# A change to a kernel

A Trainium2 kernel in raw Bass. Each change is traced through the code before it is run; then its result is given, and at the end why.

## The inputs

From the reference program:

~~~python
kernel_name = 'mk_lm_tower_d1_tok_ids2048_r4_aa84c8'
~~~

The reference program's inputs, by name, type and shape:

~~~text
x: int32 [8, 1024]
L0_tok_frequencies: float32 [50257, 64]
L0_tok_phases: float32 [50257, 64]
L0_tok_amplitudes: float32 [50257, 64]
L0_tok_W_proj: float32 [512, 128]
L0_tok_b_proj: float32 [512]
L0_tok_token_bias: float32 [50257, 512]
L0_attn_q_w: float32 [512, 512]
L0_attn_q_b: float32 [512]
L0_attn_k_w: float32 [512, 512]
L0_attn_k_b: float32 [512]
L0_attn_v_w: float32 [512, 512]
L0_attn_v_b: float32 [512]
L0_attn_o_w: float32 [512, 512]
L0_attn_o_b: float32 [512]
L0_ffn_gate_w: float32 [32, 512]
L0_ffn_bias: float32 [32]
L0_ffn_w_gate: float32 [32, 256, 512]
L0_ffn_w_up: float32 [32, 256, 512]
L0_ffn_w_down: float32 [32, 512, 256]
L0_ffn_sg: float32 [256, 512]
L0_ffn_su: float32 [256, 512]
L0_ffn_sd: float32 [512, 256]
~~~

## The kernel

This version passes the check below. Parts that the changes do not touch are left out, as marked.

~~~python
from contextlib import ExitStack
import concourse.bass as bass
from concourse import mybir
F32 = mybir.dt.float32
BF16 = mybir.dt.bfloat16
I32 = mybir.dt.int32
U32 = mybir.dt.uint32
ALU = mybir.AluOpType
ACT = mybir.ActivationFunctionType
AXX = mybir.AxisListType.X
EXP_LN_TABLES = "natural_log_exp_and_others"
P = 128
NB, T = 8, 1024
D = 512
DC = D // P
NF = 64
H, HD = 16, 32
G = H * HD // P
HG = H // G
NT = T // P
E, TOPK, INNER, CAP = 32, 6, 256, 192
MC = INNER // P
HALF = T // 2
SCALE = HD ** -0.5
ROUTED_SCALE = 1.5
LIMIT = 10.0
EPS = 1e-5
NROW = NF * 3 + D
XROW = D + 1 + E
TOKENS = NB * T
SLOT_T = CAP // 2
NEG = -1e30
def wait_from_1(eng, sem, value):
    if isinstance(value, int) and value <= 0:
        return
    eng.wait_ge(sem, value)
def wait_apart(eng, sem, value, passed):
    wait_from_1(eng, sem, value)
    eng.sem_inc(passed, 1)
class Chain:
    def __init__(self, eng, sem, before):
        self.eng, self.sem, self.before, self.n = eng, sem, before, 0
    def done(self, instruction):
        instruction.then_inc(self.sem, 1)
        self.n += 1
    def wait(self):
        wait_from_1(self.eng, self.sem, self.before + self.n)
    def wait_apart(self, passed):
        wait_apart(self.eng, self.sem, self.before + self.n, passed)
TWO_PI = 6.283185307179586
ROUND = 12582912.0
# ... lines 52 to 54 left out
PI_BELOW = 3.1415925
def embed(nc, io, dram):
    with ExitStack() as ctx:
        def sb(name, shape, dt=F32):
            return ctx.enter_context(nc.sbuf_tensor("e_" + name, shape, dt))
        def sem(name):
            return ctx.enter_context(nc.semaphore("e_" + name))
# ... lines 62 to 89 left out
        ps_wave = [ctx.enter_context(nc.psum_tensor(f"e_ps_wave{p}", [P, 512], F32)) for p in range(2)]
        ps_hid = [ctx.enter_context(nc.psum_tensor(f"e_ps_hid{p}", [P, 512], F32)) for p in range(2)]
        ps_tr = [ctx.enter_context(nc.psum_tensor(f"e_ps_tr{p}", [P, 512], F32)) for p in range(2)]
# ... lines 93 to 116 left out
        DVE_STEPS = 8 + 2 * NT + 1
        N_CONSTS = 9
        TWO = 2
# ... lines 120 to 157 left out
            def gather(pair, p):
                b = pair * 2 + p
                pool.wait_ge(rows_free[p], pair + 1)
                nc.gpsimd.tensor_copy(index[:, p, :], index_all[:, bass.ds(b * NT, NT)]).then_inc(index_done, 1)
                wait_apart(pool, index_done, b + 1, passed)
                for t in range(NT):
                    nc.gpsimd.indirect_dma_start(
                        rows[p][:, t, :], None, io["table"],
                        bass.IndirectOffsetOnAxis(ap=index[:, p, t:t + 1], axis=0)).then_inc(rows_in[p], 16)
            def add_output_bias(pair, p):
                b = pair * 2 + p
                for t in range(NT):
                    pool.wait_ge(normed_done, NT * b + t + 1)
                    nc.gpsimd.tensor_tensor(hidden[p][:, t, :], hidden[p][:, t, :], b_out[:],
                                            ALU.add).then_inc(residual_done, 1)
# ... lines 173 to 239 left out
        def _(act):
            act.sem_inc(waves_t_done, 1)
            act.sem_inc(normed_t_done, TWO)
            with act.Fori(0, NB // 2) as pair:
                for p in range(2):
# ... lines 245 to 250 left out
                    for q in range(2):
                        act.wait_ge(wave_ps_full, 2 * b + q + 1 + TWO)
                        nc.scalar.activation(waves_t[:, 4 * q:4 * q + 4, :],
                                             ps_wave[q][:].rearrange("p (t m) -> p t m", t=4),
                                             ACT.Identity).then_inc(waves_t_done, 1)
                    act.wait_ge(variance_done, b + 1)
                    nc.scalar.activation(deviation[:], deviation[:], ACT.Sqrt, bias=eps[:]).then_inc(deviation_done, 1)
                    act.wait_ge(normed_out[p], 16 * pair + 16)
                    for t in range(NT):
                        act.wait_ge(tr_ps_full, NT * b + t + 5)
                        nc.scalar.activation(normed_t[p][:, :, t * P:(t + 1) * P],
                                             ps_tr[t % 2][:].rearrange("p (c m) -> p c m", c=DC),
                                             ACT.Identity).then_inc(normed_t_done, 1)
        @block.tensor
        def _(pe):
# ... lines 266 to 297 left out
ITEMS = [(half, j, h) for half in range(2) for j in range(NT * (half + 1) // 2) for h in range(HG)]
N_ITEMS = len(ITEMS)
HALF_ITEMS = HG * NT // 2
LAG = 2
N_GROUPS = N_ITEMS // HG
HALF_GROUPS = HALF_ITEMS // HG
FINAL = G * NB
SOFT_LEAST = 2.0 ** -62
N_PROBS = HG + LAG
PIECES = HALF // P
ROWS = [(i, h, c) for i in range(NT) for h in range(HG) for c in range(1 + (i >= NT // 2))]
FIRST_LATE_ROW = HG * NT // 2
ROWS_FROM, ROWS_TO = 8, 41
MAX_SLOT = 43
N_ROW_USES = len(ROWS) + 2
PROJECTIONS = [("q", 0), ("k", 0), ("q", 1), ("k", 1), ("v", 0), ("v", 1)]
N_PROJ = len(PROJECTIONS)
QUARTERS = 4
Q_SLOTS = 11
# ... lines 317 to 331 left out
        first = 2 if tail else 0
# ... lines 333 to 339 left out
PER_QUARTER = 2 + 2 + 1 + MC + 2 + 1
assert PER_QUARTER * QUARTERS % 2 == 0 and N_PROJ % 2 == 0
def attend(nc, io, dram):
    with ExitStack() as ctx:
        def sb(name, shape, dt=F32):
            return ctx.enter_context(nc.sbuf_tensor("a_" + name, shape, dt))
        def ps(name):
            return ctx.enter_context(nc.psum_tensor("a_" + name, [P, 512], F32))
        def sem(name):
            return ctx.enter_context(nc.semaphore("a_" + name))
# ... lines 350 to 360 left out
        decay = sb("decay", [P, T])
        S2 = 2 * HD + 5
        q_first, k_first = ([sb(f"{n}_first{p}", [P, HG, T], BF16) for p in range(2)] for n in "qk")
        q_second, k_second = ([sb(f"{n}_second{p}", [P, HG, T], BF16) for p in range(2)] for n in "qk")
        normed_t = sb("normed_t", [P, DC, T])
        values = [sb(f"values{p}", [P, NT, HG // 2, 3, HD]) for p in range(2)]
        probs = [sb(f"probs{k}", [P, HALF]) for k in range(N_PROBS)]
        attn_t = sb("attn_t", [P, G, T])
        exact = [sb(f"exact{p}", [P, HALF]) for p in range(2)]
        hi, mid, lo = ([sb(f"{n}{p}", [P, HALF], BF16) for p in range(2)] for n in ("hi", "mid", "lo"))
        row_max = sb("row_max", [P, NT, HG, 2])
        max_cols = sb("max_cols", [P, NT, HG], BF16)
        max_rows = sb("max_rows", [P, T], BF16)
        unused = max_rows.rearrange("p (k t) -> p k t", k=2)
        sum_inv = sb("sum_inv", [P, HALF])
        hidden = [sb(f"hidden{j}", [P, D]) for j in range(2)]
        rows = [sb(f"rows{p}", [P, 2, XROW]) for p in range(2)]
# ... lines 378 to 395 left out
        ps_rows = [ps(f"ps_rows{k}") for k in range(2)]
        ps_scores = [ps(f"ps_scores{k}") for k in range(2)]
        ps_heads = [ps(f"ps_heads{k}") for k in range(2)]
        ps_dense = [ps(f"ps_dense{k}") for k in range(2)]
        consts_in, consts_made = sem("consts_in"), sem("consts_made")
        normed_in = sem("normed_in")
        dense_full = [sem(f"dense_full{k}") for k in range(2)]
        dense_free = [sem(f"dense_free{k}") for k in range(2)]
        hi_done, rest_done, mid_done, lo_done = (sem(n) for n in ("hi_done", "rest_done", "mid_done", "lo_done"))
        q_parts_out, k_parts_out = sem("q_parts_out"), sem("k_parts_out")
        stacks_in = [sem(f"stacks_in{k}") for k in range(2)]
        rows_full, rows_done, max_done, max_rows_in = (
            sem(n) for n in ("rows_full", "rows_done", "max_done", "max_rows_in"))
        scores_full, exp_done, attn_added = (
            sem(n) for n in ("scores_full", "exp_done", "attn_added"))
        heads_taken, sums_inverted, heads_done = sem("heads_taken"), sem("sums_inverted"), sem("heads_done")
        hidden_in = [sem(f"hidden_in{j}") for j in range(2)]
        out_stored = [sem(f"out_stored{j}") for j in range(2)]
        tail_step = sem("tail_step")
        var_done, rstd_log, rstd_guessed, normed_done = (
            sem(n) for n in ("var_done", "rstd_log", "rstd_guessed", "normed_done"))
        gate_e_done, inner_done = sem("gate_e_done"), sem("inner_done")
        minus_abs_done, soft_e_done, soft_ln_done, soft_done, root_log, root_guessed = (
            sem(n) for n in ("minus_abs_done", "soft_e_done", "soft_ln_done", "soft_done", "root_log", "root_guessed"))
        counted, placed, scattered, rows_free = (sem(n) for n in ("counted", "placed", "scattered", "rows_free"))
        passed = sem("passed")
        consts = [(q_w, "q_w"), (k_w, "k_w"), (v_w, "v_w"), (o_w, "o_w"), (sg, "sg"), (su, "su"), (sd, "sd"),
                  (router_w, "router_w"), (q_b, "q_b"), (k_b, "k_b"), (router_b, "router_b"),
                  (ident, "c_ident"), (experts_row, "c_experts"), (token, "c_token"), (decay, "c_decay")]
        before_f = probs[0][:, 0:P]
        query_rows_f = attn_t[2 * HD:S2, 0, :]
        key_rows_f = attn_t[2 * HD:S2, 1, :]
        N_CONSTS = len(consts) + 3
        N_MADE = 3
        FREE = 16
        PART_READS = 16 * 6
        SCATTERS = 16 * 2 * TOPK
        TAIL_STEPS = 47
        def dense_before(s, tails, n):
            return N_PROJ // 2 * (s + 1) + PER_QUARTER * QUARTERS // 2 * tails + n // 2
        def shape(n):
            half, j, h = ITEMS[n]
            i0 = max(half * HALF, j * P)
            return half, j, h, i0, (half + 1) * HALF - i0
        def row_items(n):
            k = N_ROWS_PER(n), N_ROWS_PER(n + 1)
            return range(*k)
        def N_ROWS_PER(n):
            return min(max(n - ROWS_FROM, 0), ROWS_TO - ROWS_FROM) * len(ROWS) // (ROWS_TO - ROWS_FROM)
        def row_shape(k):
            i, h, c = ROWS[k]
            return i, h, c, c * HALF, min((i + 1) * P, (c + 1) * HALF) - c * HALF
        def number_of(uses, kind, arg):
            return next(n for slot in uses for k, a, n in slot if (k, a) == (kind, arg))
        block = ctx.enter_context(nc.Block())
        @block.sync
        def _(sp):
# ... lines 453 to 460 left out
            def load_normed(b):
                sp.dma_start(normed_t[:], dram["normed_t"][b]).then_inc(normed_in, 16)
            def write_parts(s, p, k):
                cols = slice(k // 2 * HALF, (k // 2 + 1) * HALF)
                parts, order, done = ((dram["q_parts"], (mid, hi, lo), q_parts_out) if k % 2 == 0 else
                                      (dram["k_parts"], (lo, hi, mid, hi), k_parts_out))
                wait_apart(sp, stacks_in[k // 2], PART_READS * (s - 1), passed)
                wait_from_1(sp, lo_done, 4 * s + k + 1)
                for n, src in enumerate(order):
                    sp.dma_start(parts[p, :, n, :, cols], src[k % 2][:]).then_inc(done, 16)
            def read_stacks(s, p, k):
                cols = slice(k // 2 * HALF, (k // 2 + 1) * HALF)
                if k % 2 == 0:
                    src = dram["q_parts"][p].rearrange("h n d t -> (n d) h t")
                    wait_apart(sp, q_parts_out, 16 * 3 * (2 * s + k // 2 + 1), passed)
                    moves = ((q_first, 0, 0), (q_first, 2 * HD, 0), (q_second, 0, HD))
                else:
                    src = dram["k_parts"][p].rearrange("h n d t -> (n d) h t")
# ... lines 479 to 481 left out
                for dst, to, at in moves:
                    sp.dma_start(dst[p][to:to + 2 * HD, :, cols], src[at:at + 2 * HD, :, cols]).then_inc(stacks_in[k // 2], 16)
            def stacks(s, p):
                write_parts(s, p, 0)
                write_parts(s, p, 1)
                for k in (2, 3):
                    read_stacks(s, p, k - 2)
                    write_parts(s, p, k)
                read_stacks(s, p, 2)
                read_stacks(s, p, 3)
            def move_maxima(s, p):
                wait_from_1(sp, rows_done, N_ROW_USES * (s + 1))
                for h in range(HG):
                    sp.dma_start(k_second[p][2 * HD:2 * HD + 1, h, :],
                                 max_rows[h:h + 1, :]).then_inc(max_rows_in, 16)
            def load_hidden(b, q, j):
                wait_from_1(sp, out_stored[j], FREE + 16 * (QUARTERS * b + q))
                rows_of = slice((2 * q + j) * P, (2 * q + j + 1) * P)
                sp.dma_start(hidden[j][:], dram["hidden"][b, rows_of, :]).then_inc(hidden_in[j], 16)
            def store_out(s, b, q, j, uses):
                n = number_of(uses, "down", (q, j))
                sp.wait_ge(dense_free[n % 2], dense_before(s, b, n) + 1)
                rows_of = slice((2 * q + j) * P, (2 * q + j + 1) * P)
                sp.dma_start(out_rows[b, rows_of, :], hidden[j][:]).then_inc(out_stored[j], 16)
            def tail(s, b, q, uses):
                for j in range(2):
                    store_out(s, b, q, j, uses)
                if q + 1 < QUARTERS:
                    for j in range(2):
                        load_hidden(b, q + 1, j)
            def step(s, g, p, b=None, last=False, tail_b=None):
                uses = plan(not last, tail_b is not None)
                if tail_b is not None:
                    for j in range(2):
                        load_hidden(tail_b, 0, j)
                if not last:
                    stacks(s + 1, 1 - p)
                if g == 2 and b is not None:
                    sp.wait_ge(dense_full[1], dense_before(s, b, 0) + N_PROJ // 2)
                    load_normed(b + 1)
                if tail_b is not None:
                    for q in range(QUARTERS - 1):
                        tail(s, tail_b, q, uses)
                if not last:
                    move_maxima(s + 1, 1 - p)
                if tail_b is not None:
                    tail(s, tail_b, QUARTERS - 1, uses)
# ... lines 529 to 546 left out
        def _(pool):
# ... lines 548 to 554 left out
            def split(s, k):
                pool.wait_ge(hi_done, 4 * s + k + 1)
                wait_from_1(pool, mid_done, 4 * s + k)
                wait_from_1(pool, lo_done, 4 * s + k)
                nc.gpsimd.tensor_tensor(exact[k % 2][:], exact[k % 2][:], hi[k % 2][:], ALU.subtract).then_inc(rest_done, 1)
                pool.wait_ge(mid_done, 4 * s + k + 1)
                nc.gpsimd.tensor_tensor(lo[k % 2][:], exact[k % 2][:], mid[k % 2][:], ALU.subtract).then_inc(lo_done, 1)
            def scatter(b, q):
                wait_apart(pool, placed, QUARTERS * b + q + 1, passed)
                for j in range(2):
                    for k in range(TOPK):
                        nc.gpsimd.indirect_dma_start(
                            slot_rows, bass.IndirectOffsetOnAxis(ap=place_i[q % 2][:, j, k:k + 1], axis=0), rows[q % 2][:, j, :],
                            None, bounds_check=E * CAP - 1, oob_is_err=False).then_inc(scattered, 16)
            def scatter_through(b, q):
                pool.wait_ge(scattered, SCATTERS * (QUARTERS * b + q + 1))
                pool.sem_inc(rows_free, 1)
            def step(s, last=False, tail_b=None):
                uses = plan(not last, tail_b is not None)
                for n in range(N_ITEMS):
                    for kind, arg, _ in uses[n]:
                        if kind in ("q", "k"):
                            split(s + 1, 2 * arg + (kind == "k"))
                    if tail_b is not None and n > 0 and n % Q_SLOTS == 0:
                        q = n // Q_SLOTS - 1
                        if q > 0:
                            scatter_through(tail_b, q - 1)
                        scatter(tail_b, q)
                if tail_b is not None:
                    scatter_through(tail_b, QUARTERS - 1)
            for k in range(4):
# ... lines 586 to 597 left out
        def _(act):
# ... lines 599 to 602 left out
            def take_projection(s, g, k, bank, before):
                wait_from_1(act, lo_done, 4 * s + k - 1)
                act.wait_ge(dense_full[bank], before + 1)
                bias, scale = (q_b, SCALE) if k % 2 == 0 else (k_b, 1.0)
                nc.scalar.activation(exact[k % 2][:], ps_dense[bank][:], ACT.Identity, bias=bias[:, g:g + 1],
                                     scale=scale).then_inc(dense_free[bank], 1)
            def soften(s, n):
                width = shape(n)[4]
                if n % HG == LAG:
                    wait_from_1(act, attn_added, N_GROUPS * s + n // HG)
                act.wait_ge(scores_full, N_ITEMS * s + n + 1)
                nc.scalar.activation(probs[n % N_PROBS][:, 0:width], ps_scores[n % 2][:, 0:width],
                                     ACT.Exp).then_inc(exp_done, 1)
            def take_heads(s, g, half, groups, waits=()):
                wait_from_1(act, heads_done, 2 * s + half)
                for semaphore, value in waits:
                    act.wait_ge(semaphore, value)
                act.wait_ge(attn_added, groups)
                for h in range(HG):
                    own, other = slice(h * HD, (h + 1) * HD), slice((h ^ 1) * HD, ((h ^ 1) + 1) * HD)
                    nc.scalar.activation(sum_inv[own, :], ps_heads[h % 2][other, :], ACT.Identity)
                    taken = nc.scalar.activation(attn_t[own, g, half * HALF:(half + 1) * HALF], ps_heads[h % 2][own, :],
                                                 ACT.Identity)
                taken.then_inc(heads_taken, 1)
            def guess_rstd(x):
                act.wait_ge(var_done, x + 1)
                nc.scalar.activation(rstd[:], variance[:], ACT.Ln).then_inc(rstd_log, 1)
                act.wait_ge(rstd_log, x + 1)
                nc.scalar.activation(rstd[:], rstd[:], ACT.Exp, scale=-0.5).then_inc(rstd_guessed, 1)
            def take_turned(j, bank, before):
                act.wait_ge(dense_full[bank], before + 1)
                nc.scalar.activation(rows_t[:, :, j * P:(j + 1) * P],
                                     ps_dense[bank][:].rearrange("p (c m) -> p c m", c=DC),
                                     ACT.Identity).then_inc(dense_free[bank], 1)
            def soften_gate(x, m, bank, before):
                wait_from_1(act, inner_done, MC * x + m)
                act.wait_ge(dense_full[bank], before + 1)
                nc.scalar.activation(gate_e[:], ps_dense[bank][:, 0:2 * P], ACT.Exp, scale=-1.0).then_inc(gate_e_done, 1)
            def soft_plus(x):
                act.wait_ge(minus_abs_done, x + 1)
                nc.scalar.activation(soft_e[:], minus_abs[:], ACT.Exp).then_inc(soft_e_done, 1)
                act.wait_ge(soft_e_done, x + 1)
                nc.scalar.activation(soft_ln[:], soft_e[:], ACT.Ln, bias=1.0).then_inc(soft_ln_done, 1)
            def guess_root(x):
                act.wait_ge(soft_done, x + 1)
                nc.scalar.activation(score[:], soft[:], ACT.Ln).then_inc(root_log, 1)
                act.wait_ge(root_log, x + 1)
                nc.scalar.activation(score[:], score[:], ACT.Exp, scale=0.5).then_inc(root_guessed, 1)
            def dense(s, g, tails, slot, tail_b):
                for kind, arg, n in slot:
# ... lines 653 to 659 left out
                    x = tail_b * QUARTERS + q
                    if kind == "out" and j == 1:
                        guess_rstd(x)
                    elif kind == "turn":
# ... lines 664 to 666 left out
                    elif kind == "up":
                        soften_gate(x, j, bank, before)
                        if j == 0:
                            guess_root(x)
            def step(s, g, tails, first=False, last=False, tail_b=None):
                uses = plan(not last, tail_b is not None)
                for n in range(N_ITEMS):
                    soften(s, n)
                    if n == LAG - 1 and not first:
                        waits = [(dense_full[k], dense_before(s, tails, 0)) for k in range(2)] if g == 1 else ()
                        take_heads(s - 1, (g - 1) % G, 1, N_GROUPS * s, waits)
                    if n == HALF_ITEMS + LAG - 1:
                        waits = ()
                        if tail_b is not None:
                            n_out = number_of(uses, "out", (1, 1))
                            waits = [(dense_full[n_out % 2], dense_before(s, tails, n_out) + 1)]
                        take_heads(s, g, 0, N_GROUPS * s + HALF_GROUPS, waits)
                    dense(s, (g + 1) % G, tails, uses[n], tail_b)
            for k, (kind, half) in enumerate(PROJECTIONS[:4]):
                take_projection(0, 0, 2 * half + (kind == "k"), k % 2, k // 2)
            step(0, 0, 0, first=True)
            with act.Fori(0, NB - 1) as b:
                for g in (1, 2, 3):
                    step(b * G + g, g, b)
                step(b * G + G, 0, b, tail_b=b)
            for g in (1, 2, 3):
                step((NB - 1) * G + g, g, NB - 1, last=(g == G - 1))
            take_heads(FINAL - 1, G - 1, 1, N_GROUPS * FINAL)
            for slot in plan(False, True):
                dense(FINAL - 1, 0, NB - 1, slot, NB - 1)
        @block.vector
        def _(dve):
# ... lines 699 to 702 left out
            for p in range(2):
                for h in range(HG):
                    nc.vector.tensor_copy(q_second[p][2 * HD:S2, h, :], query_rows_f)
                    last_copy = nc.vector.tensor_copy(k_second[p][2 * HD:S2, h, :], key_rows_f)
            last_copy.then_inc(consts_made, 1)
            dve.wait_ge(consts_made, N_MADE)
            def split(s, k, bank, before):
                done = q_parts_out if k % 2 == 0 else k_parts_out
                dve.wait_ge(dense_free[bank], before + 1)
                wait_from_1(dve, done, (3 if k % 2 == 0 else 4) * 16 * (2 * s + k // 2))
                nc.vector.tensor_copy(hi[k % 2][:], exact[k % 2][:]).then_inc(hi_done, 1)
                dve.wait_ge(rest_done, 4 * s + k + 1)
                nc.vector.tensor_copy(mid[k % 2][:], exact[k % 2][:]).then_inc(mid_done, 1)
            def take_values(s, g, p, half, bank, before):
                wait_from_1(dve, attn_added, N_GROUPS * (s - 1))
                dve.wait_ge(dense_full[bank], before + 1)
                pairs = ps_dense[bank][:].rearrange("p (t h m) -> p t h m", h=2, m=HD)
                into = values[p][:, half * NT // 2:(half + 1) * NT // 2].rearrange("p t w k m -> p (t w) k m")[:, :, 0:3:2, :]
                nc.vector.tensor_copy(into, pairs).then_inc(dense_free[bank], 1)
            def row_maximum(s, k):
                i, h, c, j0, width = row_shape(k)
                if k == 0:
                    wait_apart(dve, max_done, s, passed)
                    wait_from_1(dve, max_rows_in, 16 * HG * s)
                wait_apart(dve, rows_full, N_ROW_USES * s + k + 1, passed)
                at = T - P - i * P + j0
                nc.vector.tensor_tensor_reduce(unused[:, k % 2, 0:width], ps_rows[k % 2][:, 0:width],
                                               decay[:, at:at + width], 1.0, NEG, ALU.add, ALU.max,
                                               row_max[:, i, h, c:c + 1]).then_inc(rows_done, 1)
            def maxima(s):
                dve.wait_ge(rows_done, N_ROW_USES * s + len(ROWS))
                nc.vector.tensor_tensor(max_cols[:], row_max[:, :, :, 0], row_max[:, :, :, 1], ALU.max).then_inc(max_done, 1)
                wait_from_1(dve, max_rows_in, 16 * HG * s)
                for k in range(2):
                    dve.wait_ge(rows_full, N_ROW_USES * s + len(ROWS) + k + 1)
                    nc.vector.tensor_copy(max_rows[0:HG, k * HALF:(k + 1) * HALF], ps_rows[k][0:HG, :]).then_inc(rows_done, 1)
            def divide_heads(s, g, half, piece):
                cols = slice(piece * P, (piece + 1) * P)
                heads = attn_t[:, g, half * HALF + piece * P:half * HALF + (piece + 1) * P]
                dve.wait_ge(heads_taken, 2 * s + half + 1)
                nc.vector.reciprocal(sum_inv[:, cols], sum_inv[:, cols]).then_inc(sums_inverted, 1)
                dve.wait_ge(sums_inverted, PIECES * (2 * s + half) + piece + 1)
                instruction = nc.vector.tensor_tensor(heads, heads, sum_inv[:, cols], ALU.mult)
                if piece == PIECES - 1:
                    instruction.then_inc(heads_done, 1)
            def add_residual(x, j, bank, before, chain):
                dve.wait_ge(hidden_in[j], 16 * (x + 1))
                dve.wait_ge(dense_full[bank], before + 1)
                nc.vector.tensor_tensor(hidden[j][:], ps_dense[bank][:], hidden[j][:], ALU.add).then_inc(dense_free[bank], 1)
                dve.wait_ge(dense_free[bank], before + 1)
                chain.done(nc.vector.bn_stats(stats[:, j, :], hidden[j][:]))
                chain.wait_apart(passed)
                chain.done(nc.vector.bn_aggr(moments[:, j, :], stats[:, j, :]))
                if j == 1:
                    chain.wait()
                    nc.vector.tensor_scalar(variance[:], moments[:, :, 1], EPS, None, ALU.add).then_inc(var_done, 1)
# ... lines 759 to 772 left out
            def soft_parts(x, bank, before, chain):
                logits = ps_dense[bank][:, 0:2 * E].rearrange("p (j e) -> p j e", j=2)
                dve.wait_ge(dense_full[bank], before + 1)
                chain.done(nc.vector.tensor_scalar(plus[:], logits, 0.0, None, ALU.max))
                nc.vector.tensor_scalar(minus_abs[:], logits, 0.0, None, ALU.min).then_inc(dense_free[bank], 1)
                chain.wait()
                dve.wait_ge(dense_free[bank], before + 1)
                nc.vector.tensor_tensor(minus_abs[:], minus_abs[:], plus[:], ALU.subtract).then_inc(minus_abs_done, 1)
            def soft_sum(x, chain):
# ... lines 782 to 784 left out
                chain.done(nc.vector.scalar_tensor_tensor(soft[:], soft_w[:], 1.0, soft_e[:], ALU.subtract, ALU.subtract))
                chain.done(nc.vector.reciprocal(soft_w[:], soft_w[:]))
                chain.wait()
                chain.done(nc.vector.tensor_tensor(soft[:], soft[:], soft_w[:], ALU.mult))
# ... lines 789 to 795 left out
            def choose(x, chain):
                dve.wait_ge(root_guessed, x + 1)
                chain.done(nc.vector.reciprocal(soft_w[:], score[:]))
                chain.wait()
                chain.done(nc.vector.tensor_tensor(soft_w[:], soft_w[:], soft[:], ALU.mult))
# ... lines 801 to 832 left out
            def find_places(x, x_rows, bank, before, chain):
# ... lines 834 to 842 left out
                chain.wait()
                chain.done(nc.vector.reciprocal(total_inv[:], total[:]))
                chain.done(nc.vector.tensor_scalar(over[:], place[:], float(CAP), float(E * CAP), ALU.is_ge, ALU.mult))
                chain.done(nc.vector.scalar_tensor_tensor(place[:], top_f[:, :, 0:TOPK], float(CAP), place[:],
# ... lines 847 to 856 left out
            def gate(x, m, bank, before, chain):
                g, u = ps_dense[bank][:, 0:2 * P], ps_dense[bank][:, 2 * P:4 * P]
                dve.wait_ge(gate_e_done, MC * x + m + 1)
                chain.done(nc.vector.tensor_scalar(gate_e[:], gate_e[:], 1.0, None, ALU.add))
                chain.wait()
                chain.done(nc.vector.reciprocal(gate_e[:], gate_e[:]))
                chain.wait()
                chain.done(nc.vector.tensor_tensor(gate_e[:], g, gate_e[:], ALU.mult))
                chain.wait()
                nc.vector.tensor_tensor(gate_e[:], u, gate_e[:], ALU.mult).then_inc(dense_free[bank], 1)
                dve.wait_ge(dense_free[bank], before + 1)
                nc.vector.tensor_scalar(inner_t[:, m, :], gate_e[:], LIMIT, -LIMIT, ALU.min, ALU.max).then_inc(inner_done, 1)
            def add_shared(j, bank, before):
                dve.wait_ge(dense_full[bank], before + 1)
                nc.vector.tensor_tensor(hidden[j][:], ps_dense[bank][:], hidden[j][:], ALU.add).then_inc(dense_free[bank], 1)
            def dense(s, g, p, tails, slot, tail_b, chains):
                for kind, arg, n in slot:
# ... lines 874 to 881 left out
                    x = tail_b * QUARTERS + q
                    if kind == "out" and j == 0:
                        chains[q] = Chain(dve, tail_step, x * TAIL_STEPS)
                    chain = chains[q]
# ... lines 886 to 896 left out
                        add_shared(j, bank, before)
                    elif kind == "place":
                        find_places(x, q % 2, bank, before, chain)
                        assert chain.n == TAIL_STEPS, chain.n
            def tail_slot(n, tail_b, chains):
                if tail_b is not None and n % Q_SLOTS == 2 and n // Q_SLOTS < QUARTERS:
                    q = n // Q_SLOTS
                    normalise(tail_b * QUARTERS + q, q % 2, chains[q])
            def step(s, g, p, tails, first=False, last=False, tail_b=None):
                uses = plan(not last, tail_b is not None)
                chains = {}
                for n in range(N_ITEMS):
                    if not last:
                        for k in row_items(n):
                            row_maximum(s + 1, k)
                    if LAG <= n < LAG + PIECES and not first:
                        divide_heads(s - 1, (g - 1) % G, 1, n - LAG)
                    if HALF_ITEMS + LAG <= n < HALF_ITEMS + LAG + PIECES:
                        divide_heads(s, g, 0, n - HALF_ITEMS - LAG)
                    tail_slot(n, tail_b, chains)
                    dense(s, (g + 1) % G, 1 - p, tails, uses[n], tail_b, chains)
                    if n == MAX_SLOT and not last:
                        maxima(s + 1)
            for k, (kind, half) in enumerate(PROJECTIONS):
                if kind == "v":
                    take_values(0, 0, 0, half, k % 2, k // 2)
                else:
                    split(0, 2 * half + (kind == "k"), k % 2, k // 2)
            for k in range(len(ROWS)):
                row_maximum(0, k)
            maxima(0)
            step(0, 0, 0, 0, first=True)
            with dve.Fori(0, NB - 1) as b:
                for g in (1, 2, 3):
                    step(b * G + g, g, g % 2, b)
                step(b * G + G, 0, 0, b, tail_b=b)
            for g in (1, 2, 3):
                step((NB - 1) * G + g, g, g % 2, NB - 1, last=(g == G - 1))
            for piece in range(PIECES):
                divide_heads(FINAL - 1, G - 1, 1, piece)
            chains = {}
            for n, slot in enumerate(plan(False, True)):
                tail_slot(n, NB - 1, chains)
                dense(FINAL - 1, 0, 0, NB - 1, slot, NB - 1, chains)
        @block.tensor
        def _(pe):
            pe.wait_ge(consts_in, 16 * N_CONSTS)
            pe.wait_ge(consts_made, N_MADE)
            def project(s, g, kind, half, bank, before):
                wait_from_1(pe, dense_free[bank], before)
                w = {"q": q_w, "k": k_w, "v": v_w}[kind]
                if kind == "v":
                    for t in range(NT // 2):
                        tile = half * NT // 2 + t
                        for c in range(DC):
                            mm = nc.tensor.matmul(ps_dense[bank][:, t * P:(t + 1) * P], normed_t[:, c, tile * P:(tile + 1) * P],
                                                  w[:, c, g * P:(g + 1) * P], start=(c == 0), stop=(c == DC - 1))
                else:
                    for c in range(DC):
                        mm = nc.tensor.matmul(ps_dense[bank][:], w[:, c, g * P:(g + 1) * P],
                                              normed_t[:, c, half * HALF:(half + 1) * HALF],
                                              start=(c == 0), stop=(c == DC - 1))
                mm.then_inc(dense_full[bank], 1)
            def row_scores(s, p, k):
                i, h, c, j0, width = row_shape(k)
                if k == 0:
                    pe.wait_ge(stacks_in[0], PART_READS * (s + 1))
                if k == FIRST_LATE_ROW:
                    pe.wait_ge(stacks_in[1], PART_READS * (s + 1))
                wait_from_1(pe, rows_done, N_ROW_USES * s + k - 1)
                nc.tensor.matmul(ps_rows[k % 2][:, 0:width], k_first[p][:, h, i * P:(i + 1) * P],
                                 q_first[p][:, h, j0:j0 + width], start=True, stop=True).then_inc(rows_full, 1)
            def turn_maxima(s):
                pe.wait_ge(max_done, s + 1)
                for k in range(2):
                    pe.wait_ge(rows_done, N_ROW_USES * s + len(ROWS) + k - 1)
                    for i in range(NT // 2):
                        mm = nc.tensor.matmul(ps_rows[k][0:HG, i * P:(i + 1) * P], max_cols[:, k * NT // 2 + i, :],
                                              ident_b[:], start=True, stop=True)
                    mm.then_inc(rows_full, 1)
            def scores(s, p, n):
                half, j, h, i0, width = shape(n)
                if n == 0:
                    pe.wait_ge(max_rows_in, 16 * HG * (s + 1))
                wait_from_1(pe, exp_done, N_ITEMS * s + n - 1)
                nc.tensor.matmul(ps_scores[n % 2][:, 0:width], q_first[p][:, h, j * P:(j + 1) * P],
                                 k_first[p][:, h, i0:i0 + width], start=True, stop=False)
                if j * P == i0:
                    nc.tensor.matmul(ps_scores[n % 2][:, 0:P], mask_b[:], ident_b[:], start=False, stop=False)
                nc.tensor.matmul(ps_scores[n % 2][:, 0:width], q_second[p][0:S2, h, j * P:(j + 1) * P],
                                 k_second[p][0:S2, h, i0:i0 + width], start=False, stop=True).then_inc(scores_full, 1)
            def attend_group(s, p, m, tails):
                half, j, _, i0, width = shape(m * HG)
                if m == 0:
                    for k in range(2):
                        wait_from_1(pe, dense_free[k], dense_before(s, tails, 0))
                if m in (0, HALF_GROUPS):
                    wait_from_1(pe, heads_taken, 2 * s + half)
                pe.wait_ge(exp_done, N_ITEMS * s + HG * (m + 1))
                at = slice(i0 - half * HALF, i0 - half * HALF + width)
                last_j = (half + 1) * NT // 2 - 1
                for h in (0, 2, 1, 3):
                    strip = slice(h // 2 * 2 * HD, (h // 2 + 1) * 2 * HD)
                    mm = nc.tensor.matmul(ps_heads[h % 2][strip, at], values[p][:, j, h // 2, h % 2:h % 2 + 2, :], probs[(m * HG + h) % N_PROBS][:, 0:width],
                                          start=(j == 0), stop=(j == last_j))
                mm.then_inc(attn_added, 1)
            def out_project(b, q, j, bank, before):
                wait_from_1(pe, dense_free[bank], before)
                pe.wait_ge(heads_done, 2 * G * b + 2 * G - (1 if q < QUARTERS // 2 else 0))
                tile = 2 * q + j
                for g in range(G):
                    mm = nc.tensor.matmul(ps_dense[bank][:], attn_t[:, g, tile * P:(tile + 1) * P], o_w[:, g, :],
                                          start=(g == 0), stop=(g == G - 1))
                mm.then_inc(dense_full[bank], 1)
            def turn(x, x_rows, j, bank, before):
                wait_from_1(pe, dense_free[bank], before)
                pe.wait_ge(normed_done, 2 * x + j + 1)
                for c in range(DC):
                    mm = nc.tensor.transpose(ps_dense[bank][:, c * P:(c + 1) * P], rows[x_rows][:, j, c * P:(c + 1) * P], ident[:])
                mm.then_inc(dense_full[bank], 1)
            def route(bank, before):
                wait_from_1(pe, dense_free[bank], before)
                for j in range(2):
                    for c in range(DC):
                        mm = nc.tensor.matmul(ps_dense[bank][:, j * E:(j + 1) * E], rows_t[:, c, j * P:(j + 1) * P],
                                              router_w[:, c, :], start=(c == 0), stop=(c == DC - 1))
                mm.then_inc(dense_full[bank], 1)
            def up(m, bank, before):
                wait_from_1(pe, dense_free[bank], before)
                for k, w in enumerate((sg, su)):
                    for c in range(DC):
                        mm = nc.tensor.matmul(ps_dense[bank][:, k * 2 * P:(k + 1) * 2 * P], w[:, c, m * P:(m + 1) * P],
                                              rows_t[:, c, :], start=(c == 0), stop=(c == DC - 1))
                mm.then_inc(dense_full[bank], 1)
            def down(x, j, bank, before):
                wait_from_1(pe, dense_free[bank], before)
                pe.wait_ge(inner_done, MC * (x + 1))
                for m in range(MC):
                    mm = nc.tensor.matmul(ps_dense[bank][:], inner_t[:, m, j * P:(j + 1) * P], sd[:, m, :],
                                          start=(m == 0), stop=(m == MC - 1))
                mm.then_inc(dense_full[bank], 1)
            def count_earlier(x, bank, before):
                wait_from_1(pe, dense_free[bank], before)
                pe.wait_ge(counted, x + 1)
                nc.tensor.matmul(ps_dense[bank][:, 0:2 * E], before_b[:], chosen_b[:].rearrange("p j e -> p (j e)"),
                                 start=True, stop=False)
                nc.tensor.matmul(ps_dense[bank][:, 0:2 * E], ones_b[:], counts_b[:].rearrange("p j e -> p (j e)"),
                                 start=False, stop=True).then_inc(dense_full[bank], 1)
            def dense(s, g, tails, uses, slot, tail_b):
                for kind, arg, n in slot:
# ... lines 1047 to 1065 left out
                    elif kind == "place":
                        count_earlier(x, bank, before)
            def step(s, g, p, tails, first=False, last=False, tail_b=None, b_next=None):
                uses = plan(not last, tail_b is not None)
                for n in range(N_ITEMS):
                    items = row_items(n) if not last else ()
                    if b_next is not None and n == 0:
                        pe.wait_ge(normed_in, 16 * (b_next + 1))
                    if n == 0:
                        dense(s, (g + 1) % G, tails, uses, uses[n], tail_b)
                    scores(s, p, n)
                    for k in items:
                        row_scores(s + 1, 1 - p, k)
                    if n % HG == LAG - 1:
                        if n >= HG:
                            attend_group(s, p, n // HG - 1, tails)
                        elif not first:
                            attend_group(s - 1, 1 - p, N_GROUPS - 1, tails)
                    if n > 0:
                        dense(s, (g + 1) % G, tails, uses, uses[n], tail_b)
                    if n == MAX_SLOT and not last:
                        turn_maxima(s + 1)
# ... lines 1088 to 1104 left out
DEEP = 4
def experts(nc, io, dram):
    with ExitStack() as ctx:
        def sb(name, shape, dt=F32):
            return ctx.enter_context(nc.sbuf_tensor("x_" + name, shape, dt))
        def sem(name):
            return ctx.enter_context(nc.semaphore("x_" + name))
# ... lines 1112 to 1121 left out
        ps_turn, ps_y = ([ctx.enter_context(nc.psum_tensor(f"x_{n}{k}", [P, 512], F32)) for k in range(2)]
                         for n in ("ps_turn", "ps_y"))
        ps_up = [[ctx.enter_context(nc.psum_tensor(f"x_ps_up{p}{m}", [P, 512], F32)) for m in range(MC)] for p in range(2)]
# ... lines 1125 to 1131 left out
        def for_experts(eng, one):
            for p in range(DEEP):
                one(p, p, p)
            with eng.Fori(1, E // DEEP - 1) as four:
                for p in range(DEEP):
                    one(four * DEEP + p, p, None)
            for p in range(DEEP):
                one(E - DEEP + p, p, E - DEEP + p)
        block = ctx.enter_context(nc.Block())
        @block.sync
        def _(sp):
            sp.dma_start(ident[:], io["c_ident"]).then_inc(ident_in, 16)
            def load(e, p, known):
                wait_from_1(sp, turn_full, 2 * (e - DEEP + 1))
                wait_from_1(sp, marks_done, e - DEEP + 1)
                sp.dma_start(rows[p][:], dram["slots"][e].rearrange("(j p) x -> p j x", p=SLOT_T)).then_inc(rows_in[p], 16)
                wait_from_1(sp, up_full, MC * (e - DEEP + 1))
                sp.dma_start(w_gate[p][:], io["w_gate"][e]).then_inc(up_in[p], 16)
                sp.dma_start(w_up[p][:], io["w_up"][e]).then_inc(up_in[p], 16)
                wait_from_1(sp, down_full, 2 * (e - DEEP + 1))
                sp.dma_start(w_down[p][:], io["w_down"][e]).then_inc(down_in[p], 16)
            for_experts(sp, load)
        @block.tensor
        def _(pe):
            def turn(e, p, times):
                pe.wait_ge(rows_in[p], 16 * times)
                for j in range(2):
                    wait_from_1(pe, rows_t_done, 2 * (e - 1) + j + 1)
                    for c in range(DC):
                        mm = nc.tensor.transpose(ps_turn[j][:, c * SLOT_T:(c + 1) * SLOT_T],
                                                 rows[p][:, j, c * P:(c + 1) * P], ident[0:SLOT_T, 0:SLOT_T])
                    mm.then_inc(turn_full, 1)
            def up(e, p, times):
                pe.wait_ge(rows_t_done, 2 * (e + 1))
                pe.wait_ge(up_in[p], 32 * times)
                for m in range(MC):
                    wait_from_1(pe, inner_done, MC * (e - 2) + m + 1)
                    for k, w in enumerate((w_gate[p], w_up[p])):
                        for c in range(DC):
                            mm = nc.tensor.matmul(ps_up[p % 2][m][:, k * CAP:(k + 1) * CAP], w[:, c, m * P:(m + 1) * P],
                                                  rows_t[p % 2][:, c, :], start=(c == 0), stop=(c == DC - 1))
                    mm.then_inc(up_full, 1)
            def down(e, p, times):
                pe.wait_ge(down_in[p], 16 * times)
                pe.wait_ge(inner_done, MC * (e + 1))
                for j in range(2):
                    wait_from_1(pe, y_done, 2 * (e - 1) + j + 1)
                    for m in range(MC):
                        mm = nc.tensor.matmul(ps_y[j][0:SLOT_T, :], inner_t[p % 2][:, m, j * SLOT_T:(j + 1) * SLOT_T],
                                              w_down[p][:, m, :], start=(m == 0), stop=(m == MC - 1))
                    mm.then_inc(down_full, 1)
            def expert(e, p, known, four):
                if known is None or known + 1 < E:
                    up(e + 1, (p + 1) % DEEP, four + (p + 1) // DEEP + 1)
                if known is None or known + 2 < E:
                    turn(e + 2, (p + 2) % DEEP, four + (p + 2) // DEEP + 1)
                down(e, p, four + 1)
# ... lines 1189 to 1200 left out
        def _(act):
            act.preload_act_table_set(EXP_LN_TABLES)
            def take_turned(e, p):
                for j in range(2):
                    act.wait_ge(turn_full, 2 * e + j + 1)
                    nc.scalar.activation(rows_t[p % 2][:, :, j * SLOT_T:(j + 1) * SLOT_T],
                                         ps_turn[j][:, 0:DC * SLOT_T].rearrange("p (c m) -> p c m", c=DC),
                                         ACT.Identity).then_inc(rows_t_done, 1)
            def soften(e, p):
                for m in range(MC):
                    wait_from_1(act, inner_done, MC * (e - 1) + m + 1)
                    act.wait_ge(up_full, MC * e + m + 1)
                    nc.scalar.activation(gate_e[m][:], ps_up[p % 2][m][:, 0:CAP], ACT.Exp, scale=-1.0).then_inc(gate_e_done, 1)
            def expert(e, p, known):
                if known is None or known + 1 < E:
                    soften(e + 1, p + 1)
                if known is None or known + 2 < E:
                    take_turned(e + 2, p)
# ... lines 1219 to 1224 left out
            def take_marks(e, p, times):
                dve.wait_ge(rows_in[p], 16 * times)
                wait_from_1(dve, added, 32 * (e - DEEP + 1))
                nc.vector.tensor_copy(weight[p][:].unsqueeze(2), rows[p][:, :, bass.ds(D + 1 + e, 1)])
                nc.vector.tensor_copy(index[p][:], rows[p][:, :, D]).then_inc(marks_done, 1)
# ... lines 1230 to 1244 left out
            def weigh(e, p):
                dve.wait_ge(marks_done, e + 1)
                for j in range(2):
                    dve.wait_ge(down_full, 2 * e + j + 1)
                    nc.vector.tensor_scalar(y[p][:, j, :], ps_y[j][0:SLOT_T, :], weight[p][:, j:j + 1], None,
                                            ALU.mult).then_inc(y_done, 1)
            def expert(e, p, known, four):
                if known is None or known + 1 < E:
                    take_marks(e + 1, (p + 1) % DEEP, four + (p + 1) // DEEP + 1)
                    gate(e + 1, p + 1)
                weigh(e, p)
# ... lines 1256 to 1265 left out
        def _(pool):
            def add(e, p, known):
                wait_apart(pool, y_done, 2 * (e + 1), passed)
                wait_apart(pool, added, 32 * e, passed)
                for j in range(2):
                    nc.gpsimd.indirect_dma_start(
                        io["out"], bass.IndirectOffsetOnAxis(ap=index[p][:, j:j + 1], axis=0), y[p][:, j, :],
                        None, compute_op=ALU.add).then_inc(added, 16)
            for_experts(pool, add)
            pool.wait_ge(added, 32 * E)
def build(nc, io):
    dram = {
        "hidden": nc.dram_tensor("d_hidden", (NB, T, D), F32, kind="Internal").ap(),
        "normed_t": nc.dram_tensor("d_normed_t", (NB, P, DC, T), F32, kind="Internal").ap(),
        "slots": nc.dram_tensor("d_slots", (E, CAP, XROW), F32, kind="Internal").ap(),
        "q_parts": nc.dram_tensor("d_q_parts", (2, HG, 3, HD, T), BF16, kind="Internal").ap(),
        "k_parts": nc.dram_tensor("d_k_parts", (2, HG, 4, HD, T), BF16, kind="Internal").ap(),
    }
    embed(nc, io, dram)
    attend(nc, io, dram)
    experts(nc, io, dram)
# ... lines 1287 to 1289 left out
    def rows(v):
        return np.ascontiguousarray(np.broadcast_to(v, (P,) + v.shape))
    def chunked(w):
        return np.ascontiguousarray(w.T.reshape(w.shape[1] // P, P, w.shape[0]).transpose(1, 0, 2))
    def chunked3(w):
        n, o, i = w.shape
        return np.ascontiguousarray(w.transpose(0, 2, 1).reshape(n, i // P, P, o).transpose(0, 2, 1, 3))
# ... lines 1297 to 1327 left out
def kernel(**inputs):
    import concourse.bacc as bacc
    from concourse.bass_utils import run_bass_kernel_spmd
    nc = bacc.Bacc("TRN2", target_bir_lowering=False, num_devices=1)
    arrays = layout(inputs)
    io = {name: nc.dram_tensor(name, v.shape, mybir.dt.from_np(v.dtype), kind="ExternalInput").ap()
          for name, v in arrays.items()}
    io["out"] = nc.dram_tensor("out", (TOKENS + CAP, D), F32, kind="ExternalOutput").ap()
    build(nc, io)
    result = run_bass_kernel_spmd(nc, [arrays], core_ids=[0])
    return result.results[0]["out"][:TOKENS].reshape(NB, T, D)
~~~

## The check

Each version is built for the chip and then run in the instruction-level simulator with its race detector on. The run must end, and the outputs must be finite and agree with the reference within bounds. A version can fail by a data race, a semaphore race, a deadlock, NaN or inf, wrong values, a read of memory that it has not written, or a refusal by the build. The simulator fills memory that was never written with NaN and refuses most reads of bytes that still belong to an earlier tile.

## Change 1, to the kernel above

~~~diff
--- before.py
+++ after.py
@@ -408,7 +408,8 @@
             sem(n) for n in ("rows_full", "rows_done", "max_done", "max_rows_in"))
         scores_full, exp_done, attn_added = (
             sem(n) for n in ("scores_full", "exp_done", "attn_added"))
-        heads_taken, sums_inverted, heads_done = sem("heads_taken"), sem("sums_inverted"), sem("heads_done")
+        heads_taken, sums_taken, sums_inverted, heads_done = (
+            sem(n) for n in ("heads_taken", "sums_taken", "sums_inverted", "heads_done"))
         hidden_in = [sem(f"hidden_in{j}") for j in range(2)]
         out_stored = [sem(f"out_stored{j}") for j in range(2)]
         tail_step = sem("tail_step")
@@ -618,11 +619,11 @@
                 for semaphore, value in waits:
                     act.wait_ge(semaphore, value)
                 act.wait_ge(attn_added, groups)
-                for h in range(HG):
-                    own, other = slice(h * HD, (h + 1) * HD), slice((h ^ 1) * HD, ((h ^ 1) + 1) * HD)
-                    nc.scalar.activation(sum_inv[own, :], ps_heads[h % 2][other, :], ACT.Identity)
-                    taken = nc.scalar.activation(attn_t[own, g, half * HALF:(half + 1) * HALF], ps_heads[h % 2][own, :],
-                                                 ACT.Identity)
+                into = attn_t[:, g, half * HALF:(half + 1) * HALF]
+                nc.scalar.activation(into, ps_heads[0][:], ACT.Identity)
+                for h in (1, 3):
+                    own = slice(h * HD, (h + 1) * HD)
+                    taken = nc.scalar.activation(into[own, :], ps_heads[1][own, :], ACT.Identity)
                 taken.then_inc(heads_taken, 1)
             def guess_rstd(x):
                 act.wait_ge(var_done, x + 1)
@@ -736,11 +737,19 @@
                 for k in range(2):
                     dve.wait_ge(rows_full, N_ROW_USES * s + len(ROWS) + k + 1)
                     nc.vector.tensor_copy(max_rows[0:HG, k * HALF:(k + 1) * HALF], ps_rows[k][0:HG, :]).then_inc(rows_done, 1)
+            def take_sums(s, half, groups):
+                wait_from_1(dve, heads_done, 2 * s + half)
+                dve.wait_ge(attn_added, groups)
+                for h in range(HG):
+                    own, other = slice(h * HD, (h + 1) * HD), slice((h ^ 1) * HD, ((h ^ 1) + 1) * HD)
+                    taken = nc.vector.tensor_copy(sum_inv[own, :], ps_heads[h % 2][other, :])
+                taken.then_inc(sums_taken, 1)
             def divide_heads(s, g, half, piece):
                 cols = slice(piece * P, (piece + 1) * P)
                 heads = attn_t[:, g, half * HALF + piece * P:half * HALF + (piece + 1) * P]
+                dve.wait_ge(sums_taken, 2 * s + half + 1)
+                nc.vector.reciprocal(sum_inv[:, cols], sum_inv[:, cols]).then_inc(sums_inverted, 1)
                 dve.wait_ge(heads_taken, 2 * s + half + 1)
-                nc.vector.reciprocal(sum_inv[:, cols], sum_inv[:, cols]).then_inc(sums_inverted, 1)
                 dve.wait_ge(sums_inverted, PIECES * (2 * s + half) + piece + 1)
                 instruction = nc.vector.tensor_tensor(heads, heads, sum_inv[:, cols], ALU.mult)
                 if piece == PIECES - 1:
@@ -909,6 +918,10 @@
                     if not last:
                         for k in row_items(n):
                             row_maximum(s + 1, k)
+                    if n == LAG and not first:
+                        take_sums(s - 1, 1, N_GROUPS * s)
+                    if n == HALF_ITEMS + LAG:
+                        take_sums(s, 0, N_GROUPS * s + HALF_GROUPS)
                     if LAG <= n < LAG + PIECES and not first:
                         divide_heads(s - 1, (g - 1) % G, 1, n - LAG)
                     if HALF_ITEMS + LAG <= n < HALF_ITEMS + LAG + PIECES:
@@ -932,6 +945,7 @@
                 step(b * G + G, 0, 0, b, tail_b=b)
             for g in (1, 2, 3):
                 step((NB - 1) * G + g, g, g % 2, NB - 1, last=(g == G - 1))
+            take_sums(FINAL - 1, 1, N_GROUPS * FINAL)
             for piece in range(PIECES):
                 divide_heads(FINAL - 1, G - 1, 1, piece)
             chains = {}
@@ -992,6 +1006,7 @@
                         wait_from_1(pe, dense_free[k], dense_before(s, tails, 0))
                 if m in (0, HALF_GROUPS):
                     wait_from_1(pe, heads_taken, 2 * s + half)
+                    wait_from_1(pe, sums_taken, 2 * s + half)
                 pe.wait_ge(exp_done, N_ITEMS * s + HG * (m + 1))
                 at = slice(i0 - half * HALF, i0 - half * HALF + width)
                 last_j = (half + 1) * NT // 2 - 1
~~~

### Trace

1. Hunks in order.
 - Semaphores: `sums_taken` is added beside `heads_taken`, `sums_inverted` and `heads_done`.
 - `take_heads` (ScalarE): the four copies into `sum_inv` go. The four head copies become one whole-bank copy of `ps_heads[0]` and two 32-partition copies of `ps_heads[1]`, all into `attn_t[:, g, half]`.
 - VectorE: new `take_sums` makes four copies from `ps_heads[0/1]` into `sum_inv`. `divide_heads` waits `sums_taken` before the reciprocal and `heads_taken` after it.
 - VectorE `step`: `take_sums` is called at n = 2 (not first) and at n = HALF_ITEMS + LAG = 16 + 2 = 18.
 - VectorE tail: `take_sums(FINAL - 1, 1, N_GROUPS * FINAL)`.
 - PE `attend_group`: an added wait on `sums_taken`, 2s + half.

2. Does the whole-bank copy give the right heads? PE writes `ps_heads[h % 2][strip, at]` with `values[p][:, j, h // 2, h % 2:h % 2 + 2, :]`. `take_values` fills blocks 0 and 2 of the three, so the middle block supplies the sums. h = 0 puts the head at 0..31 and sums at 32..63 of bank 0. h = 2 puts the head at 64..95 and sums at 96..127 of bank 0. h = 1 puts sums at 0..31 and the head at 32..63 of bank 1, and h = 3 does the same at 64..127. The first activation therefore puts heads 0 and 2 in place with sums in quadrants 1 and 3. The h = 1 and h = 3 copies overwrite those quadrants. The final bytes are right if the writes land in program order. Every partition of both banks has been written, since j = 0 starts with the full 512 columns.

3. Are the sums right? `sum_inv[0:32]` comes from bank 0 rows 32..63, the sums of h = 0. `sum_inv[32:64]` comes from bank 1 rows 0..31, the sums of h = 1. h = 2 and h = 3 follow likewise. VectorE may read fp32 PSUM and write SBUF, with one input per copy. The operands are legal.

4. Is `sum_inv` protected? Its former ScalarE writer is gone. `take_sums` waits `heads_done` 2s + half, which the last multiply of the previous half increments. For s = 0, half 0 the value is 0 and is skipped, with no earlier use. The next half waits 1. The last, s = 31, half 1, waits 63, and 63 halves are finished by then. The reciprocal waits `sums_taken` 2s + half + 1, incremented by the fourth copy. VectorE is strict FIFO, and the copies feed one counter on the last of them, as the earlier ScalarE group did.

5. Can the new waits form a cycle? At step s, n = 1, PE issues `attend_group(s - 1, ..., N_GROUPS - 1)`, which takes `attn_added` to N_GROUPS * s = 12s. VectorE at n = 2 waits for exactly 12s. PE first needs `sums_taken` 2s at n = 5, m = 0, and `take_sums(s - 1, 1, ...)` supplies it without needing PE beyond n = 1. For half 1, HALF_GROUPS = 4: m = 3 is issued at n = 17, VectorE takes it at n = 18, and PE needs 2s + 1 at m = 4, n = 21. In the tail `attn_added` must reach 12 * 32 = 384. The PE lines that issue that last group are left out, but ScalarE's unchanged `take_heads` waits the same value. No cycle appears.

6. Is PE kept from overwriting a bank still being read? `attend_group` at m = 0 and m = 4 waits both `heads_taken` and `sums_taken`. Bank writes stay behind both readers.

7. What orders the two readers of `ps_heads` against each other? ScalarE: `act.wait_ge(attn_added, groups)`, then a read of `ps_heads[0][:]` across all four quadrants, then bank 1 quadrants 1 and 3. VectorE: `dve.wait_ge(attn_added, groups)`, then bank 0 quadrant 1 (h = 0), bank 1 quadrant 0, bank 0 quadrant 3 (h = 2), bank 1 quadrant 2. The first released pair is s = 0, half 0: both engines wait for 4, and the same matmul releases both. ScalarE reads 512 columns of bank 0, quadrants 0 to 3, while VectorE reads 512 columns of bank 0, quadrant 1. `heads_taken` is waited on by VectorE only inside `divide_heads`, after all four copies. ScalarE never waits on `sums_taken`. Nothing orders them.

8. Does a read against a read matter? The Trainium skill's page on PSUM, the Partial Sum Buffer, says that ScalarE and VectorE accesses to one bank and 32-partition quadrant collide, reads against reads included, with an error raised and mostly wrong data returned. Different quadrants would be clean, but bank 0 quadrants 1 and 3 are common to both. With both engines idle at the release this is a direct overlap. The old code had one reader, ScalarE, so the hazard is new.

9. Is the new overlapping write on ScalarE ordered? Activation 1 writes `into` on partitions 0..127. Activations 2 and 3 write `into[own, :]` on 32..63 and 96..127, the same bytes, with no increment on activation 1 and no wait between. The removed code wrote disjoint partitions in all four head copies. Could queue order close it? The skill calls ScalarE strict FIFO, yet its page on ScalarE activation LUTs says back-to-back ACTIVATEs overlap by about 93 ns. FIFO issue alone therefore does not prove that the earlier write has finished. The kernel elsewhere separates repeated writes on one engine: `unused[:, k % 2, ...]` alternates, and through `rows_full` and `rows_done` each reuse follows the completed write two rows back. `row_maximum` at k = 0 also waits on its own `max_done`. Two writes to the same `attn_t` bytes with no semaphore between them are thus a second candidate. Real values would probably still land in order, so this one shows as a race rather than as wrong numbers.

10. Are the rest of `attn_t`'s readers ordered? The multiply waits `heads_taken` 2s + half + 1, set by the h = 3 copy, and `sums_inverted`. `out_project` waits `heads_done`. The `waits` arguments on `dense_full` are still applied ahead of the writes. These places close.

11. Weighing. Arithmetic, counters and progress hold. Two unordered pairs remain, both first met in step 0 at n = 17 or 18: ScalarE and VectorE in bank 0, quadrants 1 and 3, and the overwritten quadrants of `into` on ScalarE. Both are data races. The bank conflict has both sides released by one increment, so it overlaps on nearly any schedule. The doubt is whether the detector counts two reads, or two in-order writes of one engine. The forecast is a data race.

Verdict before the run: it fails with a data race (chance of passing: 20 in 100).

### Result

The version failed with a data race.

~~~text
RaceCondition: Single-core race (core 0)
WRITE(a_attn_t) without proper synchronization with prior op WRITE(a_attn_t) which is Activation instruction #132, but this WRITE is only synchronized with Activation instructions through #129.
Prior Instruction I-2574 : ACT Activation wait:S[a_attn_added]>=4 out=[dt.float32@a_attn_t_set:[[4096, 128], [1, 512]]] in=[dt.float32@a_ps_heads0_set:[[512, 128], [1, 512]], 0, 1, 0] func=ActivationFunctionType.Identity 
Current Instruction I-2575 : ACT Activation out=[dt.float32@a_attn_t_set+131072:[[4096, 32], [1, 512]]] in=[dt.float32@a_ps_heads1_set+16384:[[512, 32], [1, 512]], 0, 1, 0] func=ActivationFunctionType.Identity 
~~~

## Trying a fix

Step 9 found this fault: I-2574, Activation #132, writes `into` on 128 partitions, and I-2575 rewrites 32..63 while synchronized only through #129. The second write needs a completion wait. Steps 7 and 8 found the unordered `ps_heads` readers, which the message does not name; `take_sums` needs one too.

~~~diff
--- before.py
+++ after.py
@@ -409,6 +409,6 @@
         scores_full, exp_done, attn_added = (
             sem(n) for n in ("scores_full", "exp_done", "attn_added"))
-        heads_taken, sums_taken, sums_inverted, heads_done = (
-            sem(n) for n in ("heads_taken", "sums_taken", "sums_inverted", "heads_done"))
+        heads_laid, heads_taken, sums_taken, sums_inverted, heads_done = (
+            sem(n) for n in ("heads_laid", "heads_taken", "sums_taken", "sums_inverted", "heads_done"))
         hidden_in = [sem(f"hidden_in{j}") for j in range(2)]
         out_stored = [sem(f"out_stored{j}") for j in range(2)]
@@ -621,5 +621,6 @@
                 act.wait_ge(attn_added, groups)
                 into = attn_t[:, g, half * HALF:(half + 1) * HALF]
-                nc.scalar.activation(into, ps_heads[0][:], ACT.Identity)
+                nc.scalar.activation(into, ps_heads[0][:], ACT.Identity).then_inc(heads_laid, 1)
+                act.wait_ge(heads_laid, 2 * s + half + 1)
                 for h in (1, 3):
                     own = slice(h * HD, (h + 1) * HD)
@@ -740,4 +741,5 @@
             def take_sums(s, half, groups):
                 wait_from_1(dve, heads_done, 2 * s + half)
+                dve.wait_ge(heads_taken, 2 * s + half + 1)
                 dve.wait_ge(attn_added, groups)
                 for h in range(HG):
~~~

`heads_laid` rises once per half, so 2s + half + 1 is the just-issued whole-bank copy, and both rewrites follow its completion. `take_sums` now reads the banks after ScalarE's last copy; `divide_heads` waited for that count at the same slot, so no new cycle appears. `attend_group` still waits for both readers. The remaining risk is a left-out line, one more semaphore or a second hidden race; each looks small. Chance of passing: 88 in 100.

The patched version passed the check.

The run confirms that the `heads_laid` wait orders both rewrites. The `take_sums` hunk had no run of its own, and the patched version was not run on a chip. The patch cures the fault, but orders more than bank 0 needs: VectorE's copies from bank 1, whose quadrants ScalarE leaves alone, also wait for `heads_taken`, giving up that overlap. By the quadrants each engine touches, four disjoint ScalarE head copies in `take_heads` would mend both, but would take back the wide copy.

## Why change 1 failed

The deciding rule is the checker's own: two writes by ScalarE instructions to the same bytes need synchronization. The head copies before the change wrote disjoint strips, so queue order had nothing to prove, and one engine read `ps_heads`.

Whether a chip is harmed by this pair is unclear. ScalarE and VectorE reads in one quadrant of a bank are a separate matter, a collision only if simultaneous (not run on a chip).

The trace in hindsight. The forecast of a data race was right, but the cause ranked first is not the reported one. Step 9 found the real pair and called it "a second candidate"; step 11 put the bank conflict ahead. Neither run settles whether the checker counts two reads: the first stopped at the writes, and the patched version orders the readers too. The counts in steps 4 and 5 hold on recount. Step 7's "the same matmul releases both" is false, and so is step 11's "both sides released by one increment". In step 0 at n = 18, VectorE first runs `row_maximum` for rows 14 and 15, whose matmuls PE issues after the group that takes `attn_added` to 4. So that count has already been reached when VectorE comes to `take_sums`. The readers are still unordered, but step 8's "both engines idle" and "direct overlap" and step 11's "overlaps on nearly any schedule" do not follow. Step 9's "probably still land in order" is a guess. Step 2 rests on left-out lines for the middle block of `values`.

To carry over. When several ScalarE copies are merged into one wide write followed by narrower corrections, check whether the later writes overlap the earlier one without a wait. When reads of a PSUM bank are split between ScalarE and VectorE, list the quadrants each reads.
